# A change to a kernel

A Trainium2 kernel in raw Bass. Each change is traced through the code before it is run; then its result is given, and at the end why.

## The inputs

From the reference program:

~~~python
kernel_name = 'mk_cond_resid_d2_seqx_r8_14b6c7'
~~~

The reference program's inputs, by name, type and shape:

~~~text
x: float32 [64, 32, 512]
itok_B_6_15: int32 [64]
itok_B_3_7: int32 [64]
L0_cond_base_weight: float32 [512, 512]
L0_cond_base_bias: float32 [512]
L0_cond_lora_A_w: float32 [32, 16, 512]
L0_cond_lora_B_w: float32 [32, 512, 16]
L1_cond_A: float32 [8, 512, 16]
L1_cond_B: float32 [8, 16, 512]
~~~

## The kernel

This version passes the check below. Lines that stand in the diff are not repeated here, as marked.

~~~python
from contextlib import ExitStack
import concourse.bass as bass
from concourse import mybir
F32 = mybir.dt.float32
F32R = mybir.dt.float32r
I32 = mybir.dt.int32
U32 = mybir.dt.uint32
ALU = mybir.AluOpType
ACT = mybir.ActivationFunctionType
P = 128
B, S, D = 64, 32, 512
R = 16
N0, N1 = 32, 8
C = D // P
NB = P // S
NBLK = B * S // P
PAIRS = NBLK // 2
WARM_UPS = 8
L0, L1 = 0, 1
HI, LO = 0, 1
GROUPS = (N0 + N1) * R // P
G_COL, BB_COL = D, D + P
ROW = BB_COL + 4
def two_lora_layers(nc, x, ids0, ids1, weight, bias, lora_a, lora_b, l1_a, l1_b, out):
    x_blocks = x.rearrange("(k a) s d -> k (a s) d", a=NB)
    out_blocks = out.rearrange("(k a) s d -> k (a s) d", a=NB)
    ctx = ExitStack()
    with ctx:
        def sb(name, shape, dtype=F32):
            return ctx.enter_context(nc.sbuf_tensor(name, shape, dtype))
        def sem(name):
            return ctx.enter_context(nc.semaphore(name))
        ids = sb("ids", [1, NBLK, 2, NB], I32)
        w_rows = sb("w_rows", [P, C, D])
        a_rows = sb("a_rows", [P, C, D])
        bw_rows = sb("bw_rows", [P, P, R])
        a1_rows = sb("a1_rows", [N1 * C, P, R])
        b1_rows = sb("b1_rows", [P, D])
        bias_all = sb("bias_all", [P, D])
# ... lines 40 to 47 stand in the diff
        a1_cols = sb("a1_cols", [P, C, N1 * R])
        b1_cols = sb("b1_cols", [P, C, P])
        c1_sum = sb("c1_sum", [P, C, P])
        by_rank_table = sb("by_rank_table", [P, GROUPS, ROW])
        ids_all = sb("ids_all", [P, 2, NBLK, NB], I32)
        ids_all_f = sb("ids_all_f", [P, 2, NBLK, NB])
        rank_mask = sb("rank_mask", [P, 2, NB])
        row_of_rank = sb("row_of_rank", [P, 2, NB], I32)
        row_of_rank_f = sb("row_of_rank_f", [P, 2, NB])
        row_terms = sb("row_terms", [P, NBLK, 2, NB])
        row_sums = sb("row_sums", [P, NBLK])
# ... lines 59 to 77 stand in the diff
        a1_in, b1_in, bias_all_in = sem("a1_in"), sem("b1_in"), sem("bias_all_in")
        x_loaded = [sem("x_loaded_even"), sem("x_loaded_odd")]
        y_stored = [sem("y_stored_even"), sem("y_stored_odd")]
        pool_step, zeros_ready = sem("pool_step"), sem("zeros_ready")
        ids_all_in, table_stored = sem("ids_all_in"), sem("table_stored")
        gathered = [sem("gathered_even"), sem("gathered_odd")]
        ident_ready, masks_ready = sem("ident_ready"), sem("masks_ready")
        rows_step, rows_ready, rows_now_ready = sem("rows_step"), sem("rows_ready"), sem("rows_now_ready")
        gather_issued = sem("gather_issued")
        filled = sem("filled")
        act_drained = sem("act_drained")
        dve_drained = sem("dve_drained")
        c1_summed, c1_lo_ready = sem("c1_summed"), sem("c1_lo_ready")
        bias_b1_step, bias_b1_ready = sem("bias_b1_step"), sem("bias_b1_ready")
        xt_filled = sem("xt_filled")
        u_filled = sem("u_filled")
        gh_filled = sem("gh_filled")
        out_filled = sem("out_filled")
# ... lines 96 to 102 stand in the diff
        FILL_BANKS = 7
        BW_FILL, A1_FILL, B1_FILL, A1_ROWS_FILL, BW_ROWS_FILL = 0, 4, 5, 6, 7
        G_FILL, W_FILL, A_FILL, C1_FILL, FILLS = 11, 12, 16, 20, 21
        BY_ACT = [f for f in range(FILLS) if f not in (B1_FILL, BW_FILL, BW_FILL + 2, BW_ROWS_FILL, BW_ROWS_FILL + 2, G_FILL)]
        BY_DVE = [f for f in range(FILLS) if f not in (A1_FILL, BW_FILL + 1, BW_FILL + 3, A1_ROWS_FILL,
                                                      BW_ROWS_FILL + 1, BW_ROWS_FILL + 3)]
        def bank(f):
            return banks[f % FILL_BANKS]
        def wait_drained(engine, f):
            engine.wait_ge(act_drained, sum(g <= f for g in BY_ACT))
            engine.wait_ge(dve_drained, sum(g <= f for g in BY_DVE))
        block = ctx.enter_context(nc.Block())
        @block.sync
        def _(sp):
            w_view = weight.rearrange("(c p) d -> p c d", p=P)
            half = D // 2
            sp.dma_start(bw_rows[:, :, :], lora_b.rearrange("n (c p) r -> (n c) p r", p=P)).then_inc(bw_in, 16)
            sp.dma_start(a1_rows[:, :, :], l1_a.rearrange("n (c p) r -> (n c) p r", p=P)).then_inc(a1_in, 16)
            sp.dma_start(b1_rows[:, :], l1_b.rearrange("n r d -> (n r) d")).then_inc(b1_in, 16)
            sp.dma_start(w_rows[:, :, 0:half], w_view[:, :, 0:half]).then_inc(w_in[0], 16)
            sp.dma_start(w_rows[:, :, half:D], w_view[:, :, half:D]).then_inc(w_in[1], 16)
            sp.dma_start(bias_all[:, :], bias.rearrange("(a n) -> a n", a=1).to_broadcast([P, D])).then_inc(bias_all_in, 16)
            for layer, ids_of in ((L0, ids0), (L1, ids1)):
                sp.dma_start(ids_all[:, layer, :, :].rearrange("p k b -> p (k b)"),
                             ids_of.rearrange("(a k) -> a k", a=1).to_broadcast([P, B])).then_inc(ids_all_in, 16)
            sp.dma_start(x_in[:, 0, :], x_blocks[0, :, :]).then_inc(x_loaded[0], 16)
            sp.dma_start(a_rows[:, :, :], lora_a.rearrange("(g n) r d -> (n r) g d", g=C)).then_inc(a_in, 16)
            for layer, ids_of in ((L0, ids0), (L1, ids1)):
                sp.dma_start(ids[0:1, :, layer, :],
                             ids_of.rearrange("(a k b) -> a k b", a=1, b=NB)).then_inc(ids_in, 16)
            sp.dma_start(x_in[:, 1, :], x_blocks[1, :, :]).then_inc(x_loaded[1], 16)
            table_view = by_rank_dram.rearrange("(g p) c -> p g c", p=P)
            def store_table(first, last, left, right):
                sp.dma_start(table_view[:, first:last, left:right],
                             by_rank_table[:, first:last, left:right]).then_inc(table_stored, 16)
            wait_drained(sp, A1_ROWS_FILL)
            store_table(GROUPS - 1, GROUPS, 0, D)
            wait_drained(sp, BW_ROWS_FILL + 1)
            store_table(0, 2, 0, D)
            wait_drained(sp, BW_ROWS_FILL + 3)
            store_table(2, 4, 0, D)
            sp.wait_ge(zeros_ready, 2)
            sp.wait_ge(bias_b1_ready, 1)
            wait_drained(sp, G_FILL)
            store_table(0, GROUPS, D, ROW)
            def load(k, slot):
                sp.wait_ge(xt_filled, k - 1)
                sp.wait_ge(xb_ready, k - 1)
                sp.dma_start(x_in[:, slot, :], x_blocks[k, :, :]).then_inc(x_loaded[slot], 16)
# ... lines 152 to 163 stand in the diff
        def _(pool):
            nc.gpsimd.memset(ident[:, :], 0.0).then_inc(pool_step, 1)
            nc.gpsimd.memset(g_sel[:, :, :, :, :], 0.0).then_inc(pool_step, 1)
            nc.gpsimd.memset(rank_mask[:, :, :], 1.0).then_inc(pool_step, 1)
            nc.gpsimd.memset(batch_mask[:, :, :], 1.0).then_inc(pool_step, 1)
            pool.wait_ge(pool_step, 4)
            nc.gpsimd.affine_select(out=ident[:, :], in_=ident[:, :], compare_op=ALU.not_equal, fill=1.0,
                                    base=0, pattern=[[-1, P]], channel_multiplier=1).then_inc(ident_ready, 1)
            nc.gpsimd.iota(row_of_rank[:, :, :], pattern=[[(N0 - 1) * R, 2], [-2 * R, NB]], base=0,
                           channel_multiplier=1).then_inc(pool_step, 1)
            bands = ((rank_mask[:, :, :], [[-R, 2], [-2 * R, NB]], [[R, 2], [2 * R, NB]], R),
                     (batch_mask[:, :, :], [[-S, NB], [0, S]], [[S, NB], [0, S]], S))
            for band, below, above, height in bands:
                nc.gpsimd.affine_select(out=band, in_=band, compare_op=ALU.is_ge, fill=0.0, base=0,
                                        pattern=below, channel_multiplier=1).then_inc(pool_step, 1)
            pool.wait_ge(pool_step, 7)
            for band, below, above, height in bands:
                nc.gpsimd.affine_select(out=band, in_=band, compare_op=ALU.is_ge, fill=0.0, base=height - 1,
                                        pattern=above, channel_multiplier=-1).then_inc(masks_ready, 1)
            for s in range(2):
                nc.gpsimd.affine_select(out=g_sel[:, s, :, :, :], in_=g_sel[:, s, :, :, :],
                                        compare_op=ALU.not_equal, fill=1.0, base=0, pattern=[[-1, P]],
                                        channel_multiplier=1).then_inc(masks_ready, 1)
            nc.gpsimd.memset(by_rank_table[:, :, BB_COL:ROW], 0.0).then_inc(zeros_ready, 1)
# ... lines 188 to 194 stand in the diff
                pool.wait_ge(rows_now_ready, k + 1)
                pool.sem_inc(gather_issued, 1)
                nc.gpsimd.indirect_dma_start(out=gathered_rows[:, slot, :], out_offset=None, in_=by_rank_dram[:, :],
                                             in_offset=bass.IndirectOffsetOnAxis(ap=rows_now[slot][:, :], axis=0),
                                             ).then_inc(gathered[slot], 16)
            def up_low(k, slot):
# ... lines 201 to 233 stand in the diff
                ids[0:1, bass.ds(k, 1), layer, :], engines=[engine.engine], min_val=0,
                max_val=(N0, N1)[layer] - 1,
                skip_runtime_bounds_check_because="the inputs index the adapter tables")
            return values
        @block.tensor
        def _(pe):
            def fill_room(f):
                if f >= FILL_BANKS:
                    wait_drained(pe, f - FILL_BANKS)
            pe.wait_ge(warm_ready, 1)
            for _ in range(WARM_UPS):
                nc.tensor.matmul(banks[XT][:, 0:P], warm[:, :], warm[:, :], start=True, stop=True)
            pe.wait_ge(ident_ready, 1)
            pe.wait_ge(bw_in, 16)
            for q in range(4):
                for r in range(4):
                    last = nc.tensor.transpose(bank(BW_FILL + q)[:, r * P:(r + 1) * P], bw_rows[:, :, 4 * q + r],
                                               ident[:, :])
                last.then_inc(filled, 1)
            pe.wait_ge(a1_in, 16)
            for r in range(R):
                last = nc.tensor.transpose(bank(A1_FILL)[:, r * N1 * C:(r + 1) * N1 * C], a1_rows[:, :, r],
                                           ident[0:N1 * C, 0:N1 * C])
            last.then_inc(filled, 1)
            pe.wait_ge(b1_in, 16)
            for c in range(C):
                last = nc.tensor.transpose(bank(B1_FILL)[:, c * P:(c + 1) * P], b1_rows[:, c * P:(c + 1) * P],
                                           ident[:, :])
            last.then_inc(filled, 1)
            wait_drained(pe, A1_FILL)
            for c in range(C):
                last = nc.tensor.transpose(bank(A1_ROWS_FILL)[:, c * P:(c + 1) * P], a1_cols[:, c, :], ident[:, :])
            last.then_inc(filled, 1)
            for g in range(4):
                fill_room(BW_ROWS_FILL + g)
                for c in range(C):
                    last = nc.tensor.transpose(bank(BW_ROWS_FILL + g)[:, c * P:(c + 1) * P],
                                               bw_cols[:, c, g * P:(g + 1) * P], ident[:, :])
                last.then_inc(filled, 1)
            wait_drained(pe, B1_FILL)
            for g in range(4):
                for oc in range(C):
                    last = nc.tensor.matmul(bank(G_FILL)[:, g * P:(g + 1) * P], bw_cols[:, oc, g * P:(g + 1) * P],
                                            b1_cols[:, oc, :], start=(oc == 0), stop=(oc == C - 1))
            last.then_inc(filled, 1)
            for c in range(C):
                fill_room(W_FILL + c)
                if c % 2 == 0:
                    pe.wait_ge(w_in[c // 2], 16)
                for oc in range(C):
                    last = nc.tensor.transpose(bank(W_FILL + c)[:, oc * P:(oc + 1) * P],
                                               w_rows[:, oc, c * P:(c + 1) * P], ident[:, :])
                last.then_inc(filled, 1)
            def transpose_x(pair, slot):
                pe.wait_ge(x_loaded[slot], pair * 16 + 16)
                for c in range(C):
                    last = nc.tensor.transpose(banks[XT][:, c * P:(c + 1) * P], x_in[:, slot, c * P:(c + 1) * P],
                                               ident[:, :])
                last.then_inc(xt_filled, 1)
            transpose_x(0, 0)
            pe.wait_ge(a_in, 16)
            for g in range(4):
                fill_room(A_FILL + g)
                for c in range(C):
                    last = nc.tensor.transpose(bank(A_FILL + g)[:, c * P:(c + 1) * P],
                                               a_rows[:, g, c * P:(c + 1) * P], ident[:, :])
                last.then_inc(filled, 1)
            fill_room(C1_FILL)
            for c in range(C):
                for oc in range(C):
# ... lines 304 to 381 stand in the diff
                return nc.scalar.activation(dst, src, ACT.Copy)
            for q in (1, 3):
                act.wait_ge(filled, BW_FILL + q + 1)
                copy(ranks_of_bw(q), by_rank(BW_FILL + q, N0)).then_inc(act_drained, 1)
            act.wait_ge(filled, A1_FILL + 1)
            copy(a1_cols[:, :, :].rearrange("p c (n r) -> p c n r", r=R), by_rank(A1_FILL, N1)).then_inc(act_drained, 1)
            act.wait_ge(filled, A1_ROWS_FILL + 1)
            copy(by_rank_table[:, GROUPS - 1, 0:D], bank(A1_ROWS_FILL)[:, :]).then_inc(act_drained, 1)
            for g in (1, 3):
                act.wait_ge(filled, BW_ROWS_FILL + g + 1)
# ... lines 392 to 448 stand in the diff
            nc.vector.memset(warm[:, :], 0.0).then_inc(warm_ready, 1)
            def low(dst, whole, high):
                return nc.vector.tensor_tensor(out=dst, in0=whole, in1=high, op=ALU.subtract)
            for q in (0, 2):
                dve.wait_ge(filled, BW_FILL + q + 1)
                nc.vector.tensor_copy(ranks_of_bw(q), by_rank(BW_FILL + q, N0)).then_inc(dve_drained, 1)
            dve.wait_ge(filled, B1_FILL + 1)
            nc.vector.tensor_copy(b1_cols[:, :, :],
                                  bank(B1_FILL)[:, :].rearrange("p (c m) -> p c m", c=C)).then_inc(dve_drained, 1)
            for g in (0, 2):
                dve.wait_ge(filled, BW_ROWS_FILL + g + 1)
                nc.vector.tensor_copy(by_rank_table[:, g, 0:D], bank(BW_ROWS_FILL + g)[:, :]).then_inc(dve_drained, 1)
            dve.wait_ge(bias_all_in, 16)
            dve.wait_ge(b1_in, 16)
            nc.vector.tensor_tensor(out=bias_b1_terms[:, :], in0=b1_rows[:, :], in1=bias_all[:, :],
                                    op=ALU.mult).then_inc(bias_b1_step, 1)
            dve.wait_ge(bias_b1_step, 1)
            dve.wait_ge(zeros_ready, 2)
            nc.vector.reduce_sum(by_rank_table[:, GROUPS - 1, BB_COL:BB_COL + 1], bias_b1_terms[:, :],
                                 axis=mybir.AxisListType.X).then_inc(bias_b1_ready, 1)
            dve.wait_ge(ids_all_in, 32)
            nc.vector.tensor_copy(ids_all_f[:, :, :, :], ids_all[:, :, :, :]).then_inc(rows_step, 1)
            dve.wait_ge(masks_ready, 2)
            nc.vector.tensor_copy(row_of_rank_f[:, :, :], row_of_rank[:, :, :]).then_inc(rows_step, 1)
            dve.wait_ge(rows_step, 2)
            for layer in (L0, L1):
                nc.vector.scalar_tensor_tensor(
                    out=row_terms[:, :, layer, :], in0=ids_all_f[:, layer, :, :], scalar=float(R),
                    in1=row_of_rank_f[:, layer, :].unsqueeze(1).to_broadcast([P, NBLK, NB]),
                    op0=ALU.mult, op1=ALU.add).then_inc(rows_step, 1)
            dve.wait_ge(rows_step, 4)
            for layer in (L0, L1):
                nc.vector.tensor_tensor(
                    out=row_terms[:, :, layer, :], in0=row_terms[:, :, layer, :],
                    in1=rank_mask[:, layer, :].unsqueeze(1).to_broadcast([P, NBLK, NB]),
                    op=ALU.mult).then_inc(rows_step, 1)
            dve.wait_ge(rows_step, 6)
            nc.vector.reduce_sum(row_sums[:, :], row_terms[:, :, :, :].rearrange("p k t b -> p k (t b)"),
                                 axis=mybir.AxisListType.X).then_inc(rows_step, 1)
            dve.wait_ge(rows_step, 7)
            nc.vector.tensor_copy(rows[:, :], row_sums[:, :]).then_inc(rows_ready, 1)
            dve.wait_ge(filled, G_FILL + 1)
            nc.vector.tensor_copy(by_rank_table[:, 0:4, G_COL:BB_COL],
# ... lines 492 to 542 stand in the diff
                low(table0_rounded[:, g * 8:g * 8 + 8, 1, :, :], by_adapter(A_FILL + g, 8),
                    table0_rounded[:, g * 8:g * 8 + 8, 0, :, :]).then_inc(dve_drained, 1)
            dve.wait_ge(dve_drained, sum(g <= B1_FILL for g in BY_DVE))
            dve.wait_ge(filled, C1_FILL + 1)
            nc.vector.tensor_tensor(out=c1_sum[:, :, :], in0=bank(C1_FILL)[:, :].rearrange("p (c m) -> p c m", c=C),
                                    in1=b1_cols[:, :, :], op=ALU.add).then_inc(c1_summed, 1)
            dve.wait_ge(c1_summed, 1)
            dve.wait_ge(act_drained, sum(g <= C1_FILL for g in BY_ACT))
            low(table1_rounded[:, :, 1, :, :], c1_sum[:, :, :].rearrange("p c (n r) -> p n c r", r=R),
                table1_rounded[:, :, 0, :, :]).then_inc(c1_lo_ready, 1)
            dve.wait_ge(c1_lo_ready, 1)
            dve.sem_inc(dve_drained, 1)
# ... lines 555 to 573 stand in the diff
    import numpy as np
    import concourse.bacc as bacc
    from concourse.bass_utils import run_bass_kernel_spmd
    nc = bacc.Bacc("TRN2", target_bir_lowering=False, num_devices=1)
    arrays, args = {}, []
    for name in _INPUTS:
        a = np.ascontiguousarray(inputs[name])
        arrays[f"in_{name}"] = a
        args.append(nc.dram_tensor(f"in_{name}", a.shape, mybir.dt.from_np(a.dtype), kind="ExternalInput").ap())
    out = nc.dram_tensor("out", (B, S, D), F32, kind="ExternalOutput").ap()
    two_lora_layers(nc, *args, out)
    return run_bass_kernel_spmd(nc, [arrays], core_ids=[0]).results[0]["out"]
~~~

## The check

Each version is built for the chip and then run in the instruction-level simulator with its race detector on. The run must end, and the outputs must be finite and agree with the reference within bounds. A version can fail by a data race, a semaphore race, a deadlock, NaN or inf, wrong values, a read of memory that it has not written, or a refusal by the build. The simulator fills memory that was never written with NaN and refuses most reads of bytes that still belong to an earlier tile.

## Change 1, to the kernel above

~~~diff
--- before.py
+++ after.py
@@ -40,8 +40,7 @@
         x_in = sb("x_in", [P, 2, D])
         ident = sb("ident", [P, P])
         batch_mask = sb("batch_mask", [P, NB, S])
-        wt_hi = sb("wt_hi", [P, C, D], F32R)
-        wt_lo = sb("wt_lo", [P, C, D], F32R)
+        wd = sb("wd", [P, 2, C, P + D + P], F32R)
         table0_rounded = sb("table0_rounded", [P, N0, 2, C, R], F32R)
         table1_rounded = sb("table1_rounded", [P, N1, 2, C, R], F32R)
         bw_cols = sb("bw_cols", [P, C, N0 * R])
@@ -59,19 +58,27 @@
         rows = sb("rows", [P, NBLK], U32)
         rows_now = [sb("rows_now_even", [P, 1], U32), sb("rows_now_odd", [P, 1], U32)]
         bias_b1_terms = sb("bias_b1_terms", [P, D])
-        sel_rounded = sb("sel_rounded", [P, 2, 2, C, NB, 2, R], F32R)
         gathered_rows = sb("gathered_rows", [P, 2, ROW])
         xt = sb("xt", [P, 2, C, 2, P], F32R)
         up_rows = sb("up_rows", [P, 2, 2, D], F32R)
+        bb_sel = sb("bb_sel", [P, 2, 1])
         g_sel = sb("g_sel", [P, 2, NB, 2, R])
-        u_lo_part = sb("u_lo_part", [P, P])
-        u_all = sb("u_all", [P, P])
+        u_blocks = sb("u_blocks", [P, P])
         u_own = sb("u_own", [P, P])
         u_sel = sb("u_sel", [P, 2, P], F32R)
         warm = sb("warm", [P, P])
+        xb = sb("xb", [P, 2, D])
         y = sb("y", [P, 2, D])
-        banks = [ctx.enter_context(nc.psum_tensor(f"bank{i}", [P, D], F32)) for i in range(8)]
-        OUT0, OUT1, U, XT = 0, 1, 2, 7
+        psum = ctx.enter_context(nc.psum_tensor("psum", [P, 8, D], F32))
+        banks = [psum[:, i, :] for i in range(8)]
+        U, XT = 4, 7
+        HALF = D // 2
+        W_LEFT, D_AT, U_AT = (0, P), (P + D, 0), ((1, HALF), (0, 0))
+        def products(slot):
+            return psum[:, 2 * slot:2 * slot + 2, W_LEFT[slot]:W_LEFT[slot] + HALF]
+        def u_of(slot):
+            at_bank, left = U_AT[slot]
+            return psum[:, 2 * slot + at_bank, left:left + P]
         by_rank_dram = nc.dram_tensor("by_rank", (GROUPS * P, ROW), F32, kind="Internal").ap()
         ids_in, a_in, bw_in = sem("ids_in"), sem("a_in"), sem("bw_in")
         w_in = [sem("w_in_first"), sem("w_in_second")]
@@ -96,7 +103,7 @@
         xt_hi_ready, xt_lo_ready = sem("xt_hi_ready"), sem("xt_lo_ready")
         up_ready, g_ready = sem("up_ready"), sem("g_ready")
         up_hi_ready, warm_ready = sem("up_hi_ready"), sem("warm_ready")
-        u_lo_part_ready, u_all_ready, u_own_ready = sem("u_lo_part_ready"), sem("u_all_ready"), sem("u_own_ready")
+        u_blocks_ready, u_own_ready = sem("u_blocks_ready"), sem("u_own_ready")
         u_hi_ready, u_ready = sem("u_hi_ready"), sem("u_ready")
         y_ready, xb_ready = sem("y_ready"), sem("xb_ready")
         sel0_ready, sel1_ready = sem("sel0_ready"), sem("sel1_ready")
@@ -152,12 +159,15 @@
             def store(k, slot):
                 sp.wait_ge(y_ready, k + 1)
                 sp.dma_start(out_blocks[k, :, :], y[:, slot, :]).then_inc(y_stored[slot], 16)
-            with sp.Fori(0, PAIRS - 1) as i:
-                for s in range(2):
-                    load(i * 2 + (s + 2), s)
-                    store(i * 2 + s, s)
-            for s in range(2):
-                store(NBLK - 2 + s, s)
+            load(2, 0)
+            with sp.Fori(0, PAIRS - 2) as i:
+                load(i * 2 + 3, 1)
+                store(i * 2, 0)
+                load(i * 2 + 4, 0)
+                store(i * 2 + 1, 1)
+            load(NBLK - 1, 1)
+            for k in range(NBLK - 4, NBLK):
+                store(k, k % 2)
             for s in range(2):
                 sp.wait_ge(y_stored[s], 16 * (NBLK // 2))
         @block.gpsimd
@@ -188,7 +198,6 @@
             nc.gpsimd.memset(by_rank_table[:, GROUPS - 1, G_COL:BB_COL], 0.0).then_inc(zeros_ready, 1)
             def gather(k, slot, free=True):
                 if free:
-                    pool.wait_ge(u_lo_part_ready, k - 1)
                     pool.wait_ge(g_ready, k - 1)
                     pool.wait_ge(up_ready, k - 1)
                 nc.gpsimd.tensor_copy(rows_now[slot][:, :], rows[:, bass.ds(k, 1)]).then_inc(rows_now_ready, 1)
@@ -201,33 +210,31 @@
                 pool.wait_ge(up_hi_ready, k + 1)
                 nc.gpsimd.tensor_tensor(out=up_rows[:, slot, LO, :], in0=gathered_rows[:, slot, 0:D],
                                         in1=up_rows[:, slot, HI, :], op=ALU.subtract).then_inc(up_ready, 1)
-            def add_bias(pair, slot, wait_store=None):
+            def add_bias(k, pair, slot, free=True):
                 pool.wait_ge(x_loaded[slot], pair * 16 + 16)
-                if wait_store is not None:
-                    pool.wait_ge(y_stored[slot], wait_store)
-                nc.gpsimd.tensor_tensor(out=y[:, slot, :], in0=x_in[:, slot, :], in1=bias_all[:, :],
+                if free:
+                    pool.wait_ge(y_ready, k - 1)
+                nc.gpsimd.tensor_tensor(out=xb[:, slot, :], in0=x_in[:, slot, :], in1=bias_all[:, :],
                                         op=ALU.add).then_inc(xb_ready, 1)
+            def step(k, slot, next_pair):
+                up_low(k, slot)
+                gather(k + 2, slot)
+                add_bias(k + 1, next_pair, 1 - slot)
             pool.wait_ge(bias_all_in, 16)
-            add_bias(0, 0)
-            add_bias(0, 1)
+            for s in range(2):
+                add_bias(s, 0, s, free=False)
             pool.wait_ge(rows_ready, 1)
             pool.wait_ge(table_stored, 4 * 16)
             gather(0, 0, free=False)
             gather(1, 1, free=False)
             up_low(0, 0)
             gather(2, 0)
-            up_low(1, 1)
-            with pool.Fori(1, PAIRS - 1) as i:
-                gather(i * 2 + 1, 1)
-                add_bias(i, 0, wait_store=i * 16)
-                up_low(i * 2, 0)
-                gather(i * 2 + 2, 0)
-                add_bias(i, 1, wait_store=i * 16)
-                up_low(i * 2 + 1, 1)
-            gather(NBLK - 1, 1)
-            add_bias(PAIRS - 1, 0, wait_store=(PAIRS - 1) * 16)
+            with pool.Fori(0, PAIRS - 2) as i:
+                step(i * 2 + 1, 1, i + 1)
+                step(i * 2 + 2, 0, i + 1)
+            step(NBLK - 3, 1, PAIRS - 1)
             up_low(NBLK - 2, 0)
-            add_bias(PAIRS - 1, 1, wait_store=(PAIRS - 1) * 16)
+            add_bias(NBLK - 1, PAIRS - 1, 1)
             up_low(NBLK - 1, 1)
         def adapters_of(engine, k, layer):
             _, values = nc.values_load_multi_w_load_instructions(
@@ -304,78 +311,89 @@
                     last = nc.tensor.matmul(bank(C1_FILL)[:, c * P:(c + 1) * P], w_rows[:, oc, c * P:(c + 1) * P],
                                             b1_cols[:, oc, :], start=(oc == 0), stop=(oc == C - 1))
             last.then_inc(filled, 1)
-            def base(k, slot, chunks):
-                dst = banks[OUT0 + slot][:, :]
+            def base(k, slot, chunks, with_w=True, with_d=True):
+                left = W_LEFT[slot]
+                regions = [[left, left + HALF, P], [left, left + HALF, P + HALF]]
+                at_bank, at = U_AT[slot]
+                if with_w and with_d:
+                    start = min(at, left)
+                    regions[at_bank] = [start, start + HALF + P, min(D_AT[slot], P + at_bank * HALF)]
+                elif with_d:
+                    regions = [None, None]
+                    regions[at_bank] = [at, at + P, D_AT[slot]]
                 for c in chunks:
-                    for n, (part, ws) in enumerate(((HI, wt_hi), (HI, wt_lo), (LO, wt_hi))):
-                        nc.tensor.matmul(dst, xt[:, slot, c, part, :], ws[:, c, :], start=(c == 0 and n == 0), stop=False)
-            def down(k, slot):
+                    for n, (x_part, w_part) in enumerate(((HI, HI), (HI, LO), (LO, HI))):
+                        for half, region in enumerate(regions):
+                            if region is not None:
+                                a, b, col = region
+                                last = nc.tensor.matmul(psum[:, 2 * slot + half, a:b], xt[:, slot, c, x_part, :],
+                                                        wd[:, w_part, c, col:col + b - a],
+                                                        start=(c == 0 and n == 0), stop=(c == C - 1 and n == 2))
+                if with_d and C - 1 in chunks:
+                    last.then_inc(u_filled, 1)
+            def wait_x(k):
                 pe.wait_ge(xt_hi_ready, k + 1)
                 pe.wait_ge(xt_lo_ready, k + 1)
+            def wait_d(k):
                 pe.wait_ge(sel0_ready, k + 1)
                 pe.wait_ge(sel1_ready, k + 1)
-                for c in range(C):
-                    nc.tensor.matmul(banks[U][:, 0:2 * P], sel_rounded[:, slot, HI, c, :, :, :],
-                                     xt[:, slot, c, :, :], start=(c == 0), stop=False)
-                    last = nc.tensor.matmul(banks[U][:, 0:P], sel_rounded[:, slot, LO, c, :, :, :],
-                                            xt[:, slot, c, HI, :], start=False, stop=(c == C - 1))
-                last.then_inc(u_filled, 1)
             def add_gh(k, slot):
                 pe.wait_ge(u_own_ready, k + 1)
                 pe.wait_ge(g_ready, k + 1)
-                nc.tensor.matmul(banks[U][:, 2 * P:3 * P], g_sel[:, slot, :, :, :], u_own[:, :],
+                nc.tensor.matmul(banks[U][:, 0:P], g_sel[:, slot, :, :, :], u_own[:, :],
                                  start=True, stop=True).then_inc(gh_filled, 1)
             def up(k, slot):
                 pe.wait_ge(up_ready, k + 1)
                 pe.wait_ge(u_ready, k + 1)
-                for n, (u_part, r_part) in enumerate(((HI, HI), (HI, LO), (LO, HI))):
-                    last = nc.tensor.matmul(banks[OUT0 + slot][:, :], u_sel[:, u_part, :],
-                                            up_rows[:, slot, r_part, :], start=False, stop=(n == 2))
+                for half in range(2):
+                    for u_part, r_part in ((HI, HI), (HI, LO), (LO, HI)):
+                        last = nc.tensor.matmul(products(slot)[:, half, :], u_sel[:, u_part, :],
+                                                up_rows[:, slot, r_part, half * HALF:(half + 1) * HALF],
+                                                start=False, stop=True, skip_group_check=True)
                 last.then_inc(out_filled, 1)
-            def step(pair, slot, y_free=True, ahead=True):
+            def step(pair, slot, y_free=True):
                 k = pair * 2 + slot
-                if ahead:
-                    transpose_x(pair + slot, 1 - slot)
+                wait_x(k)
+                transpose_x(pair + slot, 1 - slot)
+                wait_d(k)
                 if y_free:
                     pe.wait_ge(y_ready, k - 1)
-                base(k, slot, range(0, C // 2))
-                add_gh(k, slot)
-                base(k, slot, range(C // 2, C))
-                up(k, slot)
-                if ahead:
-                    down(k + 1, 1 - slot)
-            wait_drained(pe, W_FILL + 3)
-            pe.wait_ge(xt_hi_ready, 1)
-            pe.wait_ge(xt_lo_ready, 1)
+                base(k, slot, [0])
+                add_gh(k - 1, 1 - slot)
+                base(k, slot, range(1, C - 1))
+                up(k - 1, 1 - slot)
+                base(k, slot, [C - 1])
+            wait_drained(pe, A_FILL + 1)
+            wait_x(0)
             transpose_x(0, 1)
-            base(0, 0, range(C))
-            wait_drained(pe, A_FILL)
-            down(0, 0)
-            pe.wait_ge(xt_hi_ready, 2)
-            pe.wait_ge(xt_lo_ready, 2)
+            base(0, 0, range(C), with_d=False)
+            wait_d(0)
+            base(0, 0, range(C), with_w=False)
             pe.wait_ge(masks_ready, 4)
-            base(1, 1, [0])
-            add_gh(0, 0)
-            base(1, 1, [1])
-            up(0, 0)
-            down(1, 1)
-            transpose_x(1, 0)
-            base(1, 1, [2])
-            add_gh(1, 1)
-            base(1, 1, [3])
-            up(1, 1)
-            down(2, 0)
+            step(0, 1, y_free=False)
             with pe.Fori(1, PAIRS - 1) as i:
                 step(i, 0)
                 step(i, 1)
             step(PAIRS - 1, 0)
-            step(PAIRS - 1, 1, ahead=False)
+            wait_x(NBLK - 1)
+            wait_d(NBLK - 1)
+            pe.wait_ge(y_ready, NBLK - 2)
+            base(NBLK - 1, 1, range(C), with_w=False)
+            add_gh(NBLK - 2, 0)
+            base(NBLK - 1, 1, range(0, C // 2), with_d=False)
+            up(NBLK - 2, 0)
+            add_gh(NBLK - 1, 1)
+            base(NBLK - 1, 1, range(C // 2, C), with_d=False)
+            up(NBLK - 1, 1)
         def by_adapter(fill, n):
             return bank(fill)[:, :].rearrange("p (c n r) -> p n c r", c=C, n=n)
         def by_rank(fill, n):
             return bank(fill)[:, :].rearrange("p (r n c) -> p c n r", n=n, c=C)
         def ranks_of_bw(q):
             return bw_cols[:, :, :].rearrange("p c (n r) -> p c n r", r=R)[:, :, :, 4 * q:4 * q + 4]
+        def selected(slot, b, layer):
+            col = D_AT[slot] + (b * 2 + layer) * R
+            return wd[:, :, :, col:col + R]
         @block.scalar
         def _(act):
             def copy(dst, src):
@@ -392,57 +410,50 @@
                 copy(by_rank_table[:, g, 0:D], bank(BW_ROWS_FILL + g)[:, :]).then_inc(act_drained, 1)
             for c in range(C):
                 act.wait_ge(filled, W_FILL + c + 1)
-                copy(wt_hi[:, c, :], bank(W_FILL + c)[:, :]).then_inc(act_drained, 1)
+                copy(wd[:, HI, c, P:P + D], bank(W_FILL + c)[:, :]).then_inc(act_drained, 1)
             def xt_high(k, slot, free=True):
                 act.wait_ge(xt_filled, k + 1)
                 if free:
-                    act.wait_ge(out_filled, k - 1)
-                copy(xt[:, slot, :, HI, :], banks[XT][:, :].rearrange("p (c m) -> p c m", c=C)).then_inc(xt_hi_ready, 1)
+                    act.wait_ge(u_filled, k - 1)
+                copy(xt[:, slot, :, HI, :], banks[XT].rearrange("p (c m) -> p c m", c=C)).then_inc(xt_hi_ready, 1)
             def select(k, slot, free=True):
                 if free:
                     act.wait_ge(u_filled, k - 1)
                 n0 = adapters_of(act, k, L0)
                 for b in range(NB):
-                    last = copy(sel_rounded[:, slot, :, :, b, L0, :], table0_rounded[:, bass.ds(n0[b], 1), :, :, :])
+                    last = copy(selected(slot, b, L0), table0_rounded[:, bass.ds(n0[b], 1), :, :, :])
                 last.then_inc(sel0_ready, 1)
-            def up_high(k, slot, pair):
+            def up_high(k, slot, pair, free=True):
                 act.wait_ge(gathered[slot], pair * 16 + 16)
+                if free:
+                    act.wait_ge(u_filled, k)
                 copy(up_rows[:, slot, HI, :], gathered_rows[:, slot, 0:D]).then_inc(up_hi_ready, 1)
-            def u_low(k, slot):
-                act.wait_ge(u_filled, k + 1)
-                nc.scalar.activation(u_lo_part[:, :], banks[U][:, P:2 * P], ACT.Identity,
-                                     bias=gathered_rows[:, slot, BB_COL:BB_COL + 1]).then_inc(u_lo_part_ready, 1)
-            def u_high(k, free=True):
+            def u_high(k):
                 act.wait_ge(gh_filled, k + 1)
-                if free:
-                    act.wait_ge(out_filled, k)
-                copy(u_sel[:, HI, :], banks[U][:, 2 * P:3 * P]).then_inc(u_hi_ready, 1)
-            def step(k, slot, next_pair):
-                u_low(k, slot)
+                copy(u_sel[:, HI, :], banks[U][:, 0:P]).then_inc(u_hi_ready, 1)
+            def step(k, slot, pair):
+                up_high(k, slot, pair)
                 xt_high(k + 1, 1 - slot)
-                u_high(k)
+                u_high(k - 1)
                 select(k + 1, 1 - slot)
-                up_high(k + 1, 1 - slot, next_pair)
             xt_high(0, 0, free=False)
             for g in range(4):
                 act.wait_ge(filled, A_FILL + g + 1)
                 copy(table0_rounded[:, g * 8:g * 8 + 8, 0, :, :], by_adapter(A_FILL + g, 8)).then_inc(act_drained, 1)
+            act.wait_ge(ids_in, 32)
+            wait_drained(act, A_FILL + 3)
+            for s in range(2):
+                select(s, s, free=False)
             act.wait_ge(c1_summed, 1)
             copy(table1_rounded[:, :, 0, :, :],
                  c1_sum[:, :, :].rearrange("p c (n r) -> p n c r", r=R)).then_inc(act_drained, 1)
             xt_high(1, 1, free=False)
-            act.wait_ge(ids_in, 32)
-            wait_drained(act, A_FILL + 3)
-            select(0, 0, free=False)
-            up_high(0, 0, 0)
-            u_low(0, 0)
-            u_high(0, free=False)
-            select(1, 1, free=False)
-            up_high(1, 1, 0)
+            up_high(0, 0, 0, free=False)
             with act.Fori(0, PAIRS - 1) as i:
-                step(i * 2 + 1, 1, i + 1)
+                step(i * 2 + 1, 1, i)
                 step(i * 2 + 2, 0, i + 1)
-            u_low(NBLK - 1, 1)
+            up_high(NBLK - 1, 1, PAIRS - 1)
+            u_high(NBLK - 2)
             u_high(NBLK - 1)
         @block.vector
         def _(dve):
@@ -492,51 +503,52 @@
                                   bank(G_FILL)[:, :].rearrange("p (g m) -> p g m", m=P)).then_inc(dve_drained, 1)
             for c in range(C):
                 dve.wait_ge(act_drained, sum(g <= W_FILL + c for g in BY_ACT))
-                low(wt_lo[:, c, :], bank(W_FILL + c)[:, :], wt_hi[:, c, :]).then_inc(dve_drained, 1)
+                low(wd[:, LO, c, P:P + D], bank(W_FILL + c)[:, :], wd[:, HI, c, P:P + D]).then_inc(dve_drained, 1)
+            def xt_low(k, slot):
+                dve.wait_ge(xt_hi_ready, k + 1)
+                low(xt[:, slot, :, LO, :], banks[XT].rearrange("p (c m) -> p c m", c=C),
+                    xt[:, slot, :, HI, :]).then_inc(xt_lo_ready, 1)
             def select(k, slot, n1, free=True):
                 if free:
                     dve.wait_ge(u_filled, k - 1)
                 for b in range(NB):
-                    last = nc.vector.tensor_copy(sel_rounded[:, slot, :, :, b, L1, :],
-                                                 table1_rounded[:, bass.ds(n1[b], 1), :, :, :])
+                    last = nc.vector.tensor_copy(selected(slot, b, L1), table1_rounded[:, bass.ds(n1[b], 1), :, :, :])
                 last.then_inc(sel1_ready, 1)
-            def xt_low(k, slot):
-                dve.wait_ge(xt_hi_ready, k + 1)
-                low(xt[:, slot, :, LO, :], banks[XT][:, :].rearrange("p (c m) -> p c m", c=C),
-                    xt[:, slot, :, HI, :]).then_inc(xt_lo_ready, 1)
             def select_g(slot, n1, pair):
                 dve.wait_ge(gathered[slot], pair * 16 + 16)
+                nc.vector.tensor_copy(bb_sel[:, slot, :], gathered_rows[:, slot, BB_COL:BB_COL + 1])
                 for b in range(NB):
                     ranks = slice(2 * R * b, 2 * R * b + R)
                     last = nc.vector.tensor_copy(g_sel[ranks, slot, b, L1, :],
                                                  gathered_rows[ranks, slot, bass.ds(n1[b] * R + G_COL, R)])
                 last.then_inc(g_ready, 1)
-            def u_sum(k, slot):
-                dve.wait_ge(u_lo_part_ready, k + 1)
-                nc.vector.tensor_tensor(out=u_all[:, :], in0=banks[U][:, 0:P], in1=u_lo_part[:, :],
-                                        op=ALU.add).then_inc(u_all_ready, 1)
-                dve.wait_ge(u_all_ready, k + 1)
-                nc.vector.tensor_tensor(out=u_own[:, :], in0=u_all[:, :],
-                                        in1=batch_mask[:, :, :].rearrange("p b s -> p (b s)"),
-                                        op=ALU.mult).then_inc(u_own_ready, 1)
+            def transpose_u(k, slot):
+                dve.wait_ge(u_filled, k + 1)
+                nc.vector.transpose(out=u_blocks[:, :], in_=u_of(slot)).then_inc(u_blocks_ready, 1)
+                dve.wait_ge(u_blocks_ready, k + 1)
+                dve.wait_ge(g_ready, k + 1)
+                nc.vector.scalar_tensor_tensor(out=u_own[:, :], in0=u_blocks[:, :], scalar=bb_sel[:, slot, :],
+                                               in1=batch_mask[:, :, :].rearrange("p b s -> p (b s)"),
+                                               op0=ALU.add, op1=ALU.mult).then_inc(u_own_ready, 1)
             def u_split(k):
                 dve.wait_ge(u_hi_ready, k + 1)
-                low(u_sel[:, LO, :], banks[U][:, 2 * P:3 * P], u_sel[:, HI, :]).then_inc(u_ready, 1)
-            def finish(k, slot):
+                low(u_sel[:, LO, :], banks[U][:, 0:P], u_sel[:, HI, :]).then_inc(u_ready, 1)
+            def finish(k, pair, slot, stored=True):
                 dve.wait_ge(out_filled, k + 1)
                 dve.wait_ge(xb_ready, k + 1)
-                nc.vector.tensor_tensor(out=y[:, slot, :], in0=banks[OUT0 + slot][:, :], in1=y[:, slot, :],
+                if stored:
+                    dve.wait_ge(y_stored[slot], pair * 16)
+                nc.vector.tensor_tensor(out=y[:, slot, :].rearrange("p (h n) -> p h n", h=2), in0=products(slot),
+                                        in1=xb[:, slot, :].rearrange("p (h n) -> p h n", h=2),
                                         op=ALU.add).then_inc(y_ready, 1)
-            def step(k, slot, next_pair, ahead=True):
-                finish(k - 1, 1 - slot)
-                u_sum(k, slot)
-                if ahead:
-                    xt_low(k + 1, 1 - slot)
-                    n1 = adapters_of(dve, k + 1, L1)
-                    select(k + 1, 1 - slot, n1)
-                u_split(k)
-                if ahead:
-                    select_g(1 - slot, n1, next_pair)
+            def step(k, slot, last_pair, next_pair, stored=True):
+                transpose_u(k - 1, 1 - slot)
+                xt_low(k + 1, 1 - slot)
+                n1 = adapters_of(dve, k + 1, L1)
+                u_split(k - 1)
+                select(k + 1, 1 - slot, n1)
+                select_g(1 - slot, n1, next_pair)
+                finish(k - 1, last_pair, 1 - slot, stored)
             xt_low(0, 0)
             for g in range(4):
                 dve.wait_ge(act_drained, sum(h <= A_FILL + g for h in BY_ACT))
@@ -555,19 +567,23 @@
             xt_low(1, 1)
             dve.wait_ge(ids_in, 32)
             dve.wait_ge(masks_ready, 4)
-            first_n1 = adapters_of(dve, 0, L1)
-            select(0, 0, first_n1, free=False)
-            select_g(0, first_n1, 0)
-            u_sum(0, 0)
-            first_n1 = adapters_of(dve, 1, L1)
-            select(1, 1, first_n1, free=False)
-            u_split(0)
-            select_g(1, first_n1, 0)
-            with dve.Fori(0, PAIRS - 1) as i:
-                step(i * 2 + 1, 1, i + 1)
-                step(i * 2 + 2, 0, i + 1)
-            step(NBLK - 1, 1, PAIRS, ahead=False)
-            finish(NBLK - 1, 1)
+            n1_of_first = [adapters_of(dve, s, L1) for s in range(2)]
+            for s in range(2):
+                select(s, s, n1_of_first[s], free=False)
+            for s in range(2):
+                select_g(s, n1_of_first[s], 0)
+            step(1, 1, 0, 1, stored=False)
+            step(2, 0, 0, 1, stored=False)
+            with dve.Fori(1, PAIRS - 1) as i:
+                step(i * 2 + 1, 1, i, i + 1)
+                step(i * 2 + 2, 0, i, i + 1)
+            transpose_u(NBLK - 2, 0)
+            u_split(NBLK - 2)
+            dve.wait_ge(gh_filled, NBLK - 1)
+            transpose_u(NBLK - 1, 1)
+            finish(NBLK - 2, PAIRS - 1, 0)
+            u_split(NBLK - 1)
+            finish(NBLK - 1, PAIRS - 1, 1)
 _INPUTS = ["x", "itok_B_6_15", "itok_B_3_7", "L0_cond_base_weight", "L0_cond_base_bias",
            "L0_cond_lora_A_w", "L0_cond_lora_B_w", "L1_cond_A", "L1_cond_B"]
 def kernel(**inputs):
~~~

### Trace

1. Diff hunks, in order.
- `wt_hi`/`wt_lo` become `wd` [P, 2, C, 768]: columns 0:128 hold D for slot 1, 128:640 hold W, 640:768 hold D for slot 0.
- `sel_rounded`, `u_lo_part` and `u_all` go; `bb_sel`, `u_blocks` and `xb` come. PSUM is one tensor: slot 0 has banks 0-1, slot 1 banks 2-3, `U` is 4, `XT` is 7.
- Semaphores: `u_lo_part_ready` and `u_all_ready` give way to `u_blocks_ready`.
- SP: loads run one block further ahead; the last four stores are peeled.
- Pool: x + bias goes to `xb`; gather loses one wait.
- PE: `base` computes x·W and x·D in shared matmuls, `down` goes, `up` works by halves, and head and tail are rewritten.
- ACT: copies into `wd`; `u_low` goes; the order changes.
- DVE: 32×32 transpose of u, `finish` reads `products`, new head and tail.

2. Constants: NBLK = 16, PAIRS = 8, HALF = 256. Slot 0 has products at 0:256 of banks 0 and 1, with u at bank 1, 256:384. Slot 1 has products at 128:384 of banks 2 and 3, with u at bank 2, 0:128. Combined, slot 0 bank 1 is [0, 384, col 384], giving `wd` 384:768: W's second half, then D. Slot 1 bank 2 is [0, 384, col 0]: D, then W's first half. The columns are right, and each region stays in one bank.

3. Is the DVE transpose legal for a 128×128 input? The Trainium skill gives it 32×32 blocks only. u has tokens on partitions and (b, layer, r) on columns, with 32 tokens and 32 ranks per b. The diagonal blocks come out as rank × token at the right place, and `batch_mask` zeroes the others. `bb_sel` is added per rank before the mask, and DVE has one PSUM input. The transposition serves.

4. Space: `wd` takes 24 KiB against 16 for the old pair, 8 KiB of `sel_rounded` leave, and `xb` adds 4. Growth is small; D columns are filled by 4 × 2 selections of 16 in both parts before `wait_d` passes.

5. SP and Pool by hand. SP: load 2; i=0: load 3, store 0, load 4, store 1; i=5: load 13, store 10, load 14, store 11; then load 15, stores 12 to 15. A load k waits for counts k-1 of `xt_filled` and `xb_ready`, so block k-2 has been read. Pool: `step(1)` does up_low 1, gather 2+1, bias 2; `step(12)` gathers 14 and biases 13; `step(13)` gathers 15 and biases 14; the rest finishes 15. `xb` is overwritten after `y_ready` k-1, which is block k-2. Counts agree.

6. Does gather still protect `gathered_rows`? Its bias column is now read by the DVE copy to `bb_sel`, ahead of the copy that increments `g_ready` on the same FIFO queue. ACT's read is covered because `up_low` waits `up_hi_ready`. `pool.wait_ge(g_ready, k - 1)` closes it.

7. PE steady state, k=3: `wait_x(3)`, transpose block 4, `wait_d(3)`, `y_ready` ≥ 2, base chunk 0, `add_gh(2)`, chunks 1-2, `up(2)`, chunk 3, `u_filled` = 4. ACT `step(3)`: up_high 3 waits `u_filled` 3, after `up(1)` in PE order; xt_high 4; u_high 2; select 4. DVE `step(3)`: transpose_u 2, xt_low 4, u_split 2, select 4, select_g 4, finish 2. Gather 4 needs up_low 2, which needs `u_filled` 2. No cycle appears.

8. `u_sel` lost its wait on `out_filled`. `u_high(k-1)` waits `gh_filled` k, and add_gh(k-1) follows up(k-2); the Trainium skill states that MATMULs complete in program order. That is enough. `u_own` is rewritten after `u_filled` k+1, past add_gh(k-1); in the tail `dve.wait_ge(gh_filled, NBLK - 1)` does this.

9. Fill banks: `wait_drained(pe, A_FILL + 1)` covers fills to 17, the last in banks 0 to 3 (14, 15, 16, 17). Bank 4 last holds fill 18, drained by DVE before it makes `u_own` in queue order, after ACT's copy. Safe.

10. Now the written bits. In the steady state each bank gets one `start=True` per block, at c=0, n=0, then accumulates, and `up` adds with `start=False`. Does the head keep that? `base(0, 0, range(C), with_d=False)` starts banks 0 and 1 and leaves x·W in columns 0:256 of each. Then `base(0, 0, range(C), with_w=False)` has regions [None, [256, 384, 640]], and its first matmul again has `start=(c == 0 and n == 0)` true, into bank 1.

11. The Trainium skill says such a matmul clears the bits of the whole 2 KiB bank on every quadrant it writes, data untouched. All 128 partitions are written, so the bits of bank 1, columns 0:256, are clear while x·W lies there. The D matmuls set bits only on 256:384.

12. Next on bank 1 comes `up(0, 0)`, inside `step(0, 1)`: for half=1 it writes `products(0)[:, 1, :]` with `start=False`. The first one, (HI, HI), finds clear bits and overwrites; the other two accumulate. Output columns 256:512 of block 0 become LoRA term + x + bias, without x·W. Half 0 in bank 0 is intact. Does anything in between set the bits again? Between them stand only block 1's base in banks 2-3, a transpose into bank 7 and `add_gh` in bank 4. Nothing does. `skip_group_check=True` suppresses a check; it changes no bits. The values are finite but wrong.

13. The tail takes the other order: `base(15, 1, ..., with_w=False)` first, then W with `start=True` in banks 2 and 3. u is complete and only read later, so cleared bits do no harm there.

14. Does the tail share a bank between engines? `transpose_u(NBLK - 1, 1)` reads bank 2, 0:128, after `u_filled` 16 and `gh_filled` 15. PE, after add_gh(14), goes straight to W chunks 0-1 in bank 2, 128:384, with no wait. Bytes differ, but bank and quadrants are the same; by the Trainium skill that is a PSUM collision if the accesses coincide. DVE first does u_split(14), after ACT's u_high(14), while twelve matmuls run, so an overlap is plausible though dependent on timing. Bytes do not overlap, so an ordinary byte race is absent.

15. Weighing: step 12 holds on every schedule, since PE order alone produces it; step 14 depends on timing and on the conflict being reported while running. The forecast is wrong values in the second half of block 0's columns, with a bank conflict in the tail as the alternative.

Verdict before the run: it gives wrong values (chance of passing: 14 in 100).

### Result

The version failed with a data race.

~~~text
PsumBankConflict: PSUM bank conflict (core 0): DVE READ(psum) and the earlier PE WRITE(psum) both use PSUM bank 2, partitions 0-31, and nothing orders them: the earlier instruction is PE instruction #686 and engine DVE is only synchronized with PE instructions through #675.
Prior Instruction I-725 :  PE Matmult out=[dt.float32@psum_set+1152:[[4096, 128], [1, 256]]] in=[dt.float32r@wd_set+896:[[6144, 128], [1, 256]], dt.float32r@xt_set+1408:[[2048, 128], [1, 128]]] start_tensor_calc=False stop_tensor_calc=False tile_size=(128, 128) tile_position=(0, 0) 
Current Instruction I-1630 : DVE StreamTranspose wait:S[u_filled]>=16 out=[dt.float32@u_blocks_set:[[128, 128], [1, 128]]] in=[dt.float32@psum_set+1024:[[4096, 128], [1, 128]]]  update:S[u_blocks_ready]++1
~~~

## Trying a fix

Step 14 found it: DVE I-1630 is `transpose_u(NBLK - 1, 1)` on bank 2; PE #686 is a chunk-1 W matmul at column 128, past #675, likely `add_gh(14)`. PE needs a wait on `u_blocks_ready`. Steps 10 to 12 give a second fault, in bank 1, also mended.

~~~diff
--- before.py
+++ after.py
@@ -312,5 +312,5 @@
                                             b1_cols[:, oc, :], start=(oc == 0), stop=(oc == C - 1))
             last.then_inc(filled, 1)
-            def base(k, slot, chunks, with_w=True, with_d=True):
+            def base(k, slot, chunks, with_w=True, with_d=True, halves=(0, 1)):
                 left = W_LEFT[slot]
                 regions = [[left, left + HALF, P], [left, left + HALF, P + HALF]]
@@ -325,5 +325,5 @@
                     for n, (x_part, w_part) in enumerate(((HI, HI), (HI, LO), (LO, HI))):
                         for half, region in enumerate(regions):
-                            if region is not None:
+                            if region is not None and half in halves:
                                 a, b, col = region
                                 last = nc.tensor.matmul(psum[:, 2 * slot + half, a:b], xt[:, slot, c, x_part, :],
@@ -367,7 +367,7 @@
             wait_x(0)
             transpose_x(0, 1)
-            base(0, 0, range(C), with_d=False)
+            base(0, 0, range(C), with_d=False, halves=(0,))
             wait_d(0)
-            base(0, 0, range(C), with_w=False)
+            base(0, 0, range(C), halves=(1,))
             pe.wait_ge(masks_ready, 4)
             step(0, 1, y_free=False)
@@ -381,4 +381,5 @@
             base(NBLK - 1, 1, range(C), with_w=False)
             add_gh(NBLK - 2, 0)
+            pe.wait_ge(u_blocks_ready, NBLK)
             base(NBLK - 1, 1, range(0, C // 2), with_d=False)
             up(NBLK - 2, 0)
~~~

The sixteenth `u_blocks_ready` increment comes from the transpose that reads bank 2, so W writes follow it. That transpose needs `u_filled` 16 and `gh_filled` 15, both supplied earlier by PE, and `u_split(14)`, which needs nothing later: no cycle. In the head, bank 0 takes W early and bank 1 takes W and D together, with one start and one `u_filled` increment. A further hidden numerical fault remains the main risk, and it looks small. Chance of passing: 88 in 100.

The patched version passed the check.

The run confirms that both edits together pass; neither was tested alone, and the patched version was not run on a chip. The patch cures the conflict. "PE needs a wait on `u_blocks_ready`" is too strict, since u in another free bank would serve. Given up are the overlap of chunks 0-1 of block 15's x·W, bank 3's half included, with ACT's `u_high(14)`, DVE's `u_split(14)` and that transpose, the overlap of `up(14)` with that transpose, and the head start of block 0's x·W in bank 1.

## Why change 1 failed

The deciding rule, from the skill page and the message alike: two engines on one bank and quadrant must be ordered, even on disjoint columns. Before the change, `down` put u in `banks[U]`, and `base` wrote x·W to the `OUT0` and `OUT1` banks. In bank 1 the rule is that `start=True` clears the written bits of the whole bank on the quadrants written. A chip would be harmed where the two accesses coincide: the Trainium skill gives `PSUM_COLLISION` and mostly wrong reads. Whether they coincide on a chip was not run.

The trace in hindsight. Step 14 found the exact pair, but step 15 misranked it: "step 14 depends on timing and on the conflict being reported while running". It assumed that the check needs an actual overlap. The check has a race detector, and the message tests order alone ("nothing orders them"); no wait in the DVE tail ahead of `transpose_u(NBLK - 1, 1)` covers the x·W writes, which holds on any schedule. Step 14's remark that bytes do not overlap is true and irrelevant under the bank × quadrant rule. A detector can also stop the run before the outputs are compared.

Steps 10 to 12 remain sound by the skill page, but no run shows their fault alone: the message came first, and the patched version mends both at once. It mends the fault of steps 10 to 12 by giving bank 1 a single `start=True`, with W and D in the same matmuls.

To carry over. When a change packs two products into one PSUM bank and splits their matmuls at the head or tail, check for each access by another engine that waits, directly or through a chain, order it against every PE write to that bank and quadrant, whatever the columns. An unordered pair is a failure under the race detector without any timing argument. Check too that no second `start=True` falls in a bank and quadrant where an earlier product is still to be added to.
